# A change to a kernel

A Trainium2 kernel in raw Bass for eight cores. Each change is traced through the code before it is run; then its result is given, and at the end why.

## The inputs

The reference program's inputs, by name, type and shape, before any split over the cores:

~~~text
x: float32 [64, 128, 128]
ctx_1024: float32 [64, 120, 128]
_lenS2: int32 [64]
L0_attn_wq: float32 [128, 128]
L0_attn_wk: float32 [128, 128]
L0_attn_wv: float32 [128, 128]
L0_attn_out_w: float32 [128, 128]
L0_attn_out_b: float32 [128]
L0_xattn_W: float32 [128, 128]
L0_xattn_b: float32 [128]
L0_ffn_router_w: float32 [16, 128]
L0_ffn_bias: float32 [16]
L0_ffn_gate_w: float32 [16, 128, 128]
L0_ffn_up_w: float32 [16, 128, 128]
L0_ffn_down_w: float32 [16, 128, 128]
L0_ffn_sh_gate_w: float32 [128, 256]
L0_ffn_sh_up_w: float32 [128, 256]
L0_ffn_sh_down_w: float32 [256, 128]
~~~

## The kernel

This version passes the check below. Parts that the changes do not touch are left out, as marked.

~~~python
from contextlib import ExitStack
import concourse.bass as bass
from concourse import mybir
F32 = mybir.dt.float32
F32R = mybir.dt.float32r
BF16 = mybir.dt.bfloat16
I32 = mybir.dt.int32
ALU = mybir.AluOpType
ACT = mybir.ActivationFunctionType
AX = mybir.AxisListType
CORES = 8
BATCH, SEQ, DM = 64 // CORES, 128, 128
KEYS = 120
HEADS, HD = 16, 8
NB = 4
W = NB * SEQ
CHUNKS = BATCH // NB
HU = 4
UB = HEADS // HU
UNITS = BATCH * UB
EXPERTS, GROUPS, PICKED_GROUPS, PICKED = 16, 4, 2, 4
EPG = EXPERTS // GROUPS
SHARED = 2
ALL_E = EXPERTS + SHARED
TILE = 128 // HU
VC = HD + 1
PAIRS = [(0, 0), (0, 1), (0, 2), (1, 0), (1, 1), (2, 0)]
PARTS = 3
MASK_ROWS = SEQ // 2
ROW_GROUPS = len(PAIRS) + 1
BIAS_GROUP = len(PAIRS)
ROWS = MASK_ROWS + ROW_GROUPS * HD
FILLS = 4
EPS = 1e-5
ROUTE_SCALE = 2.5
XSCALE = float(DM) ** -0.5
SENTINEL, TAKEN = -3e38, 3e38
NEG = -1.0e13
EXPERT_ORDER = [EXPERTS, *range(EXPERTS - 1), EXPERTS + 1, EXPERTS - 1]
WARM = 15
THIRDS = 3
T_LAG, V_LAG = 2, 3
CHAIN = (("C1", 7), ("C2", 4), ("C3", 3), ("N2", 6), ("C4", 6), ("C5", 3), ("P2", 3), ("C6", 3), ("C7", 5), ("N3", 6))
LAST_CHAIN = (("C1", 7), ("C2", 4), ("C3", 3), ("N2", 6), ("C4", 6), ("C5", 5), ("P2", 6), ("C6", 4), ("C7", 3), ("N3", 8))
AFTER = (("L3", 6), ("R", 5), ("K0", 1), ("K1", 4), ("K2", 1), ("K3", 6))
LAST_AFTER = (("L3", 6), ("R", 3), ("K0", 1), ("K1", 5), ("K2", 5), ("K3", 5))
TAIL_TICKS = 1
ENTRY = (("A0 N1 A1", 0), ("A0", 1), ("AQ", 0), ("N1", 1), ("AK A3", 0), ("A1", 1), ("A4 AV", 0), ("W", 0))
BEHIND = {0: (("AQ", 1), ("AK", 1)), 1: (("A3", 1), ("AV", 1)), 2: (("A4", 1), ("W", 1)), 3: (("VW", 0), ("MK", 0), ("W", 2)),
          4: (("VW", 1),), 5: (("W", 3),), 7: (("W", 4),), 9: (("W", 5),)}
def schedule():
    order, second = [], []
# ... lines 53 to 55 left out
    def spread(steps, i):
        return [place for name, after in steps for place in [(None, i)] * (after - 1) + [(name, i)]]
    def tick():
        for chain in list(chains):
            step = chain.pop(0)
            if step[0]:
                order.append(step)
                if step[0] == "R":
                    m = step[1]
                    run = [("E", m * ALL_E)]
                    for i in range(ALL_E):
                        run += [("E", m * ALL_E + i + 1)] if i < ALL_E - 1 else []
                        run.append(("F", m * ALL_E + i))
                    experts.append(run)
            if not chain:
                chains.remove(chain)
    def expert(tail):
        if not experts:
            return
        run = experts[0]
        if run[0][0] == "E":
            order.append(run.pop(0))
            second.append(tail and len(second) % 2)
            tick()
        if run and run[0][0] == "F":
            order.append(run.pop(0))
        if not run:
            experts.pop(0)
    n = 0
    while n < UNITS + V_LAG or chains or experts:
        tail = n >= UNITS + V_LAG
        if n < UNITS:
            order.append(("S", n))
            order.extend(BEHIND.get(n, ()))
        tick()
        if T_LAG <= n < UNITS + T_LAG:
            order.append(("T", n - T_LAG))
        tick()
        expert(tail)
        tick()
        if V_LAG <= n < UNITS + V_LAG:
            v = n - V_LAG
            order.append(("V", v))
            if v % UB == UB - 1:
                g = v // UB
                last = g // NB == CHUNKS - 1
                chain = spread(LAST_CHAIN if last else CHAIN, g)
# ... lines 103 to 110 left out
ORDER, SECOND = schedule()
FIRST_E = ORDER.index(("E", 0))
OTHER = [n % 2 if ORDER.index(("T", n)) < FIRST_E else 0 for n in range(UNITS)]
class Signals:
    def __init__(self, nc, ctx):
        def sem(name):
            return ctx.enter_context(nc.semaphore(name))
        self.x_in = [sem(f"x_in{c}") for c in range(CHUNKS)]
        self.q_in, self.k_in, self.rows_in, self.late_in = (sem(f"{n}_in") for n in ("q", "k", "rows", "late"))
        self.c_in, self.gate_in, self.up_in, self.down_in = sem("c_in"), sem("gate_in"), sem("up_in"), sem("down_in")
        self.cleared = sem("cleared")
        self.high_ok, self.low_ok = sem("high_ok"), sem("low_ok")
        self.var1_ok, self.rstd1_ok, self.xn1_ok, self.xb_ok = sem("var1_ok"), sem("rstd1_ok"), sem("xn1_ok"), sem("xb_ok")
        self.xT_ps, self.xT_ok = sem("xT_ps"), sem("xT_ok")
        self.q_ps, self.k_ps, self.v_ps, self.rope_ok = sem("q_ps"), sem("k_ps"), sem("v_ps"), sem("rope_ok")
        self.q0_ok, self.k0_ok, self.q1_ok, self.k1_ok, self.q2_ok, self.k2_ok = (sem(f"{n}_ok") for n in ("q0", "k0", "q1", "k1", "q2", "k2"))
        self.qrest_ok, self.krest_ok = sem("qrest_ok"), sem("krest_ok")
        self.mask_in, self.filled = sem("mask_in"), [sem(f"filled{c}") for c in range(CHUNKS)]
        self.stack_in = [sem(f"stack_in{c}") for c in range(CHUNKS)]
        self.v_ok, self.vw_ps, self.vw_ok = sem("v_ok"), sem("vw_ps"), sem("vw_ok")
        self.s_ps, self.mx_ok, self.d_ok, self.t_ps = sem("s_ps"), sem("mx_ok"), sem("d_ok"), sem("t_ps")
        self.p_ok, self.pv_ps = sem("p_ok"), sem("pv_ps")
        self.uc_ok, self.c1_ps = sem("uc_ok"), sem("c1_ps")
        self.at_ok, self.c2_ps, self.atT_ok = sem("at_ok"), sem("c2_ps"), sem("atT_ok")
        self.c3_ps, self.x1_ok, self.xw_ok = sem("c3_ps"), sem("x1_ok"), sem("xw_ok")
        self.var2_ok, self.rstd2_ok, self.xn2_ok = sem("var2_ok"), sem("rstd2_ok"), sem("xn2_ok")
        self.c4_ps, self.xn2T_ok, self.c5_ps, self.sd_ok = sem("c4_ps"), sem("xn2T_ok"), sem("c5_ps"), sem("sd_ok")
        self.p2_ok, self.c6_ps, self.p2T_ok, self.c7_ps = sem("p2_ok"), sem("c6_ps"), sem("p2T_ok"), sem("c7_ps")
        self.x2_ok, self.var3_ok, self.rstd3_ok, self.xn3_ok = sem("x2_ok"), sem("var3_ok"), sem("rstd3_ok"), sem("xn3_ok")
        self.x3_ps, self.x3T_ok, self.x3_ok = sem("x3_ps"), sem("x3T_ok"), sem("x3_ok")
        self.r_ps, self.r_ok, self.comb_ok = sem("r_ps"), sem("r_ok"), sem("comb_ok")
        self.h_ps, self.u_ps, self.th_ok, self.a_ok = sem("h_ps"), sem("u_ps"), sem("th_ok"), sem("a_ok")
        self.g_ok, self.y_ps, self.ys_ok, self.acc_ok, self.out_ok = sem("g_ok"), sem("y_ps"), sem("ys_ok"), sem("acc_ok"), sem("out_ok")
        self.dve_step = sem("dve_step")
Q_COLS = ("ident", "wq", "wqs", "cosq", "sinq")
K_COLS = ("wk", "wks", "cosk", "sink", "wv")
LATE_COLS = ("wo", "wx", "nident", "rw", "kpos", "qpos", "before_g")
WIDTH = {"rw": EXPERTS, "kpos": KEYS, "qpos": 1, "before_g": GROUPS * GROUPS}
def columns(tile, names):
    parts, at = [], 0
    for name in names:
        parts.append(tile[:, at:at + WIDTH.get(name, 128)])
        at += WIDTH.get(name, 128)
    return parts
def width(names):
    return sum(WIDTH.get(name, 128) for name in names)
def decoder(nc, x, ctxT, lens, q_side, k_side, late, rows, gate, up, down, mask_rows, bias_rows, out):
    x_c = x.rearrange("(c b) s d -> c s b d", b=NB)
    out_c = out.rearrange("(c b) s d -> c s b d", b=NB)
    ctx = ExitStack()
    with ctx:
        def sb(name, shape, dt=F32):
            return ctx.enter_context(nc.sbuf_tensor(name, shape, dt))
        def ps(name):
            return ctx.enter_context(nc.psum_tensor(name, [128, W], F32))
        q_sb, k_sb, late_sb = sb("q_sb", [128, width(Q_COLS)]), sb("k_sb", [128, width(K_COLS)]), sb("late_sb", [128, width(LATE_COLS)])
        idf, w_q, w_qs, cos_q, sin_q = columns(q_sb, Q_COLS)
        w_k, w_ks, cos_k, sin_k, w_v = columns(k_sb, K_COLS)
        w_o, w_x, nidf, w_r, kpos, qpos, bef_g = columns(late_sb, LATE_COLS)
        rows_sb = sb("rows_sb", [128, 2 * DM + EXPERTS])
        bo_b, bx_b, rb_b = rows_sb[:, 0:DM], rows_sb[:, DM:2 * DM], rows_sb[:, 2 * DM:]
        ones_r = sb("ones_r", [128, 128], F32R)
        with nc.sbuf_tensor("gate_raw", [DM, ALL_E, 128], F32) as gate_raw, nc.sbuf_tensor("up_raw", [DM, ALL_E, 128], F32) as up_raw:
            pass
        gate_l, up_l = sb("gate_l", [DM, ALL_E, 128], F32R), sb("up_l", [DM, ALL_E, 128], F32R)
        gate_h, up_h = sb("gate_h", [DM, ALL_E, 128], F32R), sb("up_h", [DM, ALL_E, 128], F32R)
        w_d = sb("w_d", [128, ALL_E, DM])
        mhalf = sb("mhalf", [128, NB])
# ... lines 179 to 181 left out
        veps1, rstd1 = sb("veps1", [128, NB]), sb("rstd1", [128, NB])
        xn1, xn1T = sb("xn1", [SEQ, NB, DM]), sb("xn1T", [DM, CHUNKS, W])
        rope_b = sb("rope_b", [128, W])
        qr, kr = sb("qr", [128, W]), sb("kr", [128, W])
        split = sb("split", [128, PARTS, 2, W], BF16)
        stacks = [sb(f"stacks{c}", [128, HEADS, 2, W], BF16) for c in range(CHUNKS)]
        Qs, Ks = [t[:, :, 0] for t in stacks], [t[:, :, 1] for t in stacks]
        mask_sb = sb("mask_sb", [MASK_ROWS, 2, SEQ], BF16)
        Vs = sb("Vs", [SEQ, CHUNKS, NB, HEADS, VC])
        mx = sb("mx", [128, 2, HU])
        Dm = sb("Dm", [128, 2, HU, SEQ], F32R)
        PT = sb("PT", [128, 2, W])
        ctxs = sb("ctxs", [DM, BATCH, KEYS])
        len_i, len_f = sb("len_i", [128, BATCH], I32), sb("len_f", [128, BATCH])
        kmask, qmask = sb("kmask", [128, BATCH, KEYS]), sb("qmask", [128, BATCH])
        VWs = sb("VWs", [KEYS, CHUNKS, W])
        Uc = sb("Uc", [128, W])
        rsum, at, atT = sb("rsum", [128, 2, HEADS]), sb("at", [SEQ, 2, DM]), sb("atT", [DM, 2, SEQ])
        x1, xw = sb("x1", [SEQ, BATCH, DM]), sb("xw", [SEQ, BATCH, DM])
        x2 = xw
        stats, mv, veps, rstd = sb("stats", [128, 2, 6]), sb("mv", [128, 2, 2]), sb("veps", [128, 2]), sb("rstd", [128, 2])
# ... lines 203 to 223 left out
        pS, pT, pV, pX0, pX1, pH, pU, pY = (ps(n) for n in ("pS", "pT", "pV", "pX0", "pX1", "pH", "pU", "pY"))
        pX = (pX0, pX1)
        R_BANK = (pY,) * (CHUNKS - 1) + (pX[(BATCH - 1) % 2],)
        H_BANK, U_BANK, Y_BANK = (pH, pS), (pU, pT), (pY, pV)
        S_BANK, T_BANK = (pS, pH), (pT, pU)
        def unit_before(n):
            same = [k for k in range(n) if OTHER[k] == OTHER[n]]
            return same[-1] if same else None
        def third(i):
            return slice(i % THIRDS * ALL_E // THIRDS, (i % THIRDS + 1) * ALL_E // THIRDS)
        def before(e):
            same = [k for k in range(e) if SECOND[k] == SECOND[e]]
            return same[-1] if same else None
        s = Signals(nc, ctx)
        block = ctx.enter_context(nc.Block())
        STACKED = 16 * (1 + 2 * len(PAIRS))
        def group_rows(g):
            first = MASK_ROWS + g
            return slice(first, first + ROW_GROUPS * (HD - 1) + 1, ROW_GROUPS)
        def fill(engine_copy, c, k, part):
            heads = slice(part * HEADS // FILLS, (part + 1) * HEADS // FILLS)
            dst = stacks[c][0:MASK_ROWS, heads, k].rearrange("p h (b t) -> p h b t", b=NB)
            src = mask_sb[:, k, :].unsqueeze(1).unsqueeze(1).broadcast_to([MASK_ROWS, HEADS // FILLS, NB, SEQ])
            engine_copy(dst, src).then_inc(s.filled[c], 1)
        @block.sync
        def _(sp):
            def bias(c):
                sp.dma_start(stacks[c][group_rows(BIAS_GROUP)], bias_rows).then_inc(s.stack_in[c], 16)
            def stack(c, k, p):
                for g, of in enumerate(PAIRS):
                    if of[k] == p:
                        sp.dma_start(stacks[c][group_rows(g), :, k], split[:, p, k]).then_inc(s.stack_in[c], 16)
            sp.dma_start(xl[:, 0], x_c[0]).then_inc(s.x_in[0], 16)
            sp.dma_start(q_sb[:, :], q_side).then_inc(s.q_in, 16)
            sp.dma_start(mask_sb[:, :, :], mask_rows).then_inc(s.mask_in, 16)
            sp.dma_start(xl[:, 1], x_c[1]).then_inc(s.x_in[1], 16)
            sp.dma_start(k_sb[:, :], k_side).then_inc(s.k_in, 16)
            bias(0)
            sp.dma_start(late_sb[:, :], late).then_inc(s.late_in, 16)
            sp.dma_start(rows_sb[:, :], rows.unsqueeze(0).broadcast_to([128, rows.shape[0]])).then_inc(s.rows_in, 16)
            sp.dma_start(gate_raw[:, :, :], gate).then_inc(s.gate_in, 16)
            for c in range(CHUNKS):
                for p, (q_ok, k_ok) in enumerate(((s.q0_ok, s.k0_ok), (s.q1_ok, s.k1_ok), (s.q2_ok, s.k2_ok))):
                    sp.wait_ge(q_ok, c + 1)
                    stack(c, 0, p)
                    sp.wait_ge(k_ok, c + 1)
                    stack(c, 1, p)
                if c == 0:
                    bias(1)
                    sp.dma_start(len_i[:, :], lens.unsqueeze(0).broadcast_to([128, BATCH])).then_inc(s.c_in, 16)
                    sp.dma_start(ctxs[:, :, :], ctxT.rearrange("b d k -> d b k")).then_inc(s.c_in, 16)
                    sp.dma_start(up_raw[:, :, :], up).then_inc(s.up_in, 16)
                    sp.dma_start(w_d[:, :, :], down).then_inc(s.down_in, 16)
            for m in range(CHUNKS):
                sp.wait_ge(s.acc_ok, (m + 1) * ALL_E)
                sp.dma_start(out_c[m], x2[:, m * NB:(m + 1) * NB, :]).then_inc(s.out_ok, 16)
            sp.wait_ge(s.out_ok, 16 * CHUNKS)
        @block.gpsimd
        def _(pool):
            pool.memset(ones_r[:, :].bitcast(F32), 1.0).then_inc(s.cleared, 1)
            pool.memset(mhalf[:, :], -0.5).then_inc(s.cleared, 1)
            def power(dst, var):
                return pool.tensor_tensor(dst, var, mhalf[:, 0:var.shape[1]], ALU.pow)
            for step, i in ORDER:
# ... lines 288 to 300 left out
                if step == "A3":
                    pool.wait_ge(s.q0_ok, c + 1)
                    pool.tensor_tensor(qr[:, :], qr[:, :], split[:, 0, 0], ALU.subtract).then_inc(s.qrest_ok, 1)
                if step == "A4":
                    pool.wait_ge(s.q1_ok, c + 1)
                    pool.tensor_tensor(split[:, 2, 0], qr[:, :], split[:, 1, 0], ALU.subtract).then_inc(s.q2_ok, 1)
                    if c == 0:
                        for k in range(2):
                            for part in range(FILLS):
                                fill(pool.tensor_copy, 1, k, part)
                        pool.wait_ge(s.rows_in, 16)
                    pool.wait_ge(s.xn1_ok, c + 1)
                    pool.tensor_tensor(xb[:, c], xl[:, c], bo_b.unsqueeze(1).broadcast_to([128, NB, DM]), ALU.add).then_inc(s.xb_ok, 1)
                if step == "S":
                    if i == 0:
                        pool.wait_ge(s.late_in, 16)
                    pool.wait_ge(s.mx_ok, i + 1)
                    if i >= 2:
                        pool.wait_ge(s.t_ps, i - 1)
                    pool.tensor_tensor(Dm[:, i % 2], nidf.unsqueeze(1).broadcast_to([128, HU, SEQ]),
                                       mx[:, i % 2, :].unsqueeze(2).broadcast_to([128, HU, SEQ]), ALU.mult).then_inc(s.d_ok, 1)
                if step == "C3":
                    pool.wait_ge(s.var2_ok, i + 1)
                    power(rstd[:, g:g + 1], veps[:, g:g + 1]).then_inc(s.rstd2_ok, 1)
                    pool.wait_ge(s.x1_ok, i + 1)
                    pool.tensor_tensor(xw[:, i, :], x1[:, i, :], bx_b, ALU.add).then_inc(s.xw_ok, 1)
                if step == "C7":
                    pool.wait_ge(s.var3_ok, i + 1)
                    power(rstd[:, g:g + 1], veps[:, g:g + 1]).then_inc(s.rstd3_ok, 1)
                if step == "F":
# ... lines 331 to 339 left out
        def _(act):
            def copy(dst, src, signal):
                act.activation(dst, src, ACT.Copy).then_inc(signal, 1)
            act.wait_ge(s.mask_in, 16)
            for part in range(3):
                fill(lambda dst, src: act.activation(dst, src, ACT.Copy), 0, 0, part)
            for step, i in ORDER:
# ... lines 347 to 355 left out
                if step == "A3":
                    if c > 0:
                        act.wait_ge(s.stack_in[c - 1], STACKED)
                    act.wait_ge(s.rope_ok, 2 * c + 1)
                    copy(split[:, 0, 0], qr[:, :], s.q0_ok)
                    act.wait_ge(s.rope_ok, 2 * c + 2)
                    copy(split[:, 0, 1], kr[:, :], s.k0_ok)
                if step == "A4":
                    act.wait_ge(s.qrest_ok, c + 1)
                    copy(split[:, 1, 0], qr[:, :], s.q1_ok)
                    act.wait_ge(s.krest_ok, c + 1)
                    copy(split[:, 1, 1], kr[:, :], s.k1_ok)
                if step == "VW":
                    act.wait_ge(s.vw_ps, c + 1)
                    copy(VWs[:, c], pX1[0:KEYS, :], s.vw_ok)
                if step == "T":
                    act.wait_ge(s.t_ps, i + 1)
                    if i >= 2:
                        act.wait_ge(s.pv_ps, i - 1)
                    act.activation(PT[:, i % 2, :], T_BANK[OTHER[i]][:, :], ACT.Exp).then_inc(s.p_ok, 1)
                if step == "V" and i % UB == UB - 1:
                    act.wait_ge(s.pv_ps, i + 1)
                    if i // UB > 0:
                        act.wait_ge(s.c1_ps, i // UB)
                    copy(Uc[:, :], pV[:, :], s.uc_ok)
                if step == "C2":
                    act.wait_ge(s.c2_ps, i + 1)
                    copy(atT[:, g], pX[g][:, 0:SEQ], s.atT_ok)
                if step == "C4":
                    act.wait_ge(s.c4_ps, i + 1)
                    copy(xn2T[:, g], pX[g][:, 0:SEQ], s.xn2T_ok)
                if step == "P2":
                    act.wait_ge(s.sd_ok, i + 1)
                    act.activation(P2[:, g], sd[:, g], ACT.Exp, scale=XSCALE, accum_out=sum2[:, g:g + 1]).then_inc(s.p2_ok, 1)
                if step == "C6":
                    act.wait_ge(s.c6_ps, i + 1)
# ... lines 392 to 402 left out
                if step == "R":
                    act.wait_ge(s.r_ps, c + 1)
                    logits = R_BANK[c][:, 0:NB * EXPERTS].rearrange("p (b e) -> p b e", b=NB)
                    act.activation(rth[:, :, :], logits, ACT.Tanh, scale=0.5).then_inc(s.r_ok, 1)
                    act.activation(rex[:, :, :], logits, ACT.Exp, scale=-1.0).then_inc(s.r_ok, 1)
                if step == "E":
                    act.wait_ge(s.h_ps, i + 1)
                    if i >= 2:
                        act.wait_ge(s.g_ok, i - 1)
                    act.activation(th[:, i % 2, :], H_BANK[SECOND[i]][:, :], ACT.Tanh, scale=0.5).then_inc(s.th_ok, 1)
                if step == "F":
                    m, place = divmod(i, ALL_E)
# ... lines 415 to 427 left out
        def _(dve):
            steps = [0]
            def link(ins):
                steps[0] += 1
                ins.then_inc(s.dve_step, 1)
                dve.wait_ge(s.dve_step, steps[0])
            def moments(src, st, mean_var, var, signal):
                rows_n = src.shape[1]
                for q in range(rows_n):
                    last = dve.bn_stats(st[:, q, :], src[:, q, :])
                link(last)
                for q in range(rows_n):
                    last = dve.bn_aggr(mean_var[:, q, :], st[:, q, :])
                link(last)
                dve.tensor_scalar(var, mean_var[:, :, 1], EPS, None, ALU.add).then_inc(signal, 1)
            def normalise(dst, src, mean_var, dev, signal):
                for q in range(src.shape[1]):
                    last = dve.tensor_scalar(dst[:, q, :], src[:, q, :], mean_var[:, q, 0:1], dev[:, q:q + 1], ALU.subtract, ALU.mult)
                last.then_inc(signal, 1)
            def by_batch(tile):
                return tile.unsqueeze(1).broadcast_to([128, NB, SEQ])
            for step, i in ORDER:
# ... lines 450 to 465 left out
                if step in ("AQ", "AK"):
                    k = int(step == "AK")
                    ready, cos, sin, r, plain, swapped = ((s.q_ps, cos_q, sin_q, qr, pU, pY), (s.k_ps, cos_k, sin_k, kr, pX0, pX1))[k]
                    dve.wait_ge(ready, c + 1)
                    if c > 0:
                        dve.wait_ge((s.q2_ok, s.k2_ok)[k], c)
                    three = [t[:, :].rearrange("p (b t) -> p b t", b=NB) for t in (r, rope_b, plain, swapped)]
                    dve.tensor_tensor(three[0], three[2], by_batch(cos), ALU.mult)
                    if c + k > 0:
                        dve.wait_ge(s.rope_ok, 2 * c + k)
                    link(dve.tensor_tensor(three[1], three[3], by_batch(sin), ALU.mult))
                    dve.tensor_tensor(r[:, :], r[:, :], rope_b[:, :], ALU.add).then_inc(s.rope_ok, 1)
                if step == "A3":
                    dve.wait_ge(s.k0_ok, c + 1)
                    dve.tensor_tensor(kr[:, :], kr[:, :], split[:, 0, 1], ALU.subtract).then_inc(s.krest_ok, 1)
                if step == "A4":
                    dve.wait_ge(s.k1_ok, c + 1)
                    if c == 0:
                        dve.wait_ge(s.krest_ok, 1)
                    dve.tensor_tensor(split[:, 2, 1], kr[:, :], split[:, 1, 1], ALU.subtract).then_inc(s.k2_ok, 1)
                if step == "W":
                    raw, hi, lo = ((gate_raw, gate_h, gate_l), (up_raw, up_h, up_l))[i // THIRDS]
                    dve.wait_ge(s.high_ok, i + 1)
                    dve.tensor_tensor(lo[:, third(i), :], raw[:, third(i), :], hi[:, third(i), :].bitcast(F32), ALU.subtract).then_inc(s.low_ok, 1)
                if step == "MK":
                    dve.wait_ge(s.c_in, 32)
                    dve.wait_ge(s.late_in, 16)
                    link(dve.tensor_copy(len_f[:, :], len_i[:, :]))
                    link(dve.tensor_tensor(qmask[:, :], qpos.broadcast_to([128, BATCH]), len_f[:, :], ALU.is_ge))
                    for q in range(BATCH):
                        last = dve.tensor_scalar(kmask[:, q, :], kpos, len_f[:, q:q + 1], NEG, ALU.is_ge, ALU.mult)
                    link(last)
                if step == "S":
                    dve.wait_ge(s.s_ps, i + 1)
                    if i >= 2:
                        dve.wait_ge(s.d_ok, i - 1)
                    dve.reduce_max(mx[:, i % 2, :], S_BANK[OTHER[i]][:, :].rearrange("p (j k) -> p j k", j=HU), AX.X).then_inc(s.mx_ok, 1)
                if step == "C1":
                    dve.wait_ge(s.c1_ps, i + 1)
                    heads = pX[g][:, :].rearrange("p (h d) -> p h d", d=TILE)
                    link(dve.reciprocal(rsum[:, g, :], heads[:, :, HD]))
                    dve.tensor_tensor(at[:, g].rearrange("p (h d) -> p h d", d=HD), heads[:, :, 0:HD],
                                      rsum[:, g, :].unsqueeze(2).broadcast_to([128, HEADS, HD]), ALU.mult).then_inc(s.at_ok, 1)
                if step == "C3":
                    dve.wait_ge(s.c3_ps, i + 1)
                    dve.wait_ge(s.xb_ok, i // NB + 1)
                    dve.tensor_tensor(x1[:, i, :], pX[g][:, 0:DM], xb[:, i // NB, i % NB, :], ALU.add).then_inc(s.x1_ok, 1)
                    dve.wait_ge(s.x1_ok, i + 1)
                    moments(x1[:, i:i + 1, :], stats[:, one], mv[:, one], veps[:, one], s.var2_ok)
# ... lines 515 to 517 left out
                if step == "C5":
                    dve.wait_ge(s.c5_ps, i + 1)
                    link(dve.scalar_tensor_tensor(sm[:, g], kmask[:, i, :], qmask[:, i:i + 1], pX[g][:, 0:KEYS], ALU.mult, ALU.add))
                    link(dve.reduce_max(smax[:, one], sm[:, g], AX.X))
                    dve.tensor_scalar(sd[:, g], sm[:, g], smax[:, one], None, ALU.subtract).then_inc(s.sd_ok, 1)
                if step == "C6":
                    dve.wait_ge(s.p2_ok, i + 1)
                    link(dve.reciprocal(rsum2[:, one], sum2[:, one]))
                if step == "C7":
                    dve.wait_ge(s.c7_ps, i + 1)
                    dve.wait_ge(s.xw_ok, i + 1)
                    dve.scalar_tensor_tensor(x2[:, i, :], pX[g][:, 0:DM], rsum2[:, one], xw[:, i, :], ALU.mult, ALU.add).then_inc(s.x2_ok, 1)
                    dve.wait_ge(s.x2_ok, i + 1)
                    moments(x2[:, i:i + 1, :], stats[:, one], mv[:, one], veps[:, one], s.var3_ok)
# ... lines 532 to 534 left out
                if step == "L3":
                    dve.wait_ge(s.x3T_ok, 2 * c + 2)
                    dve.tensor_tensor(x3l[:, c], x3T[:, :, :].rearrange("p b t -> p (b t)"), x3h[:, c].bitcast(F32), ALU.subtract).then_inc(s.x3_ok, 1)
                if step[0] == "K":
                    chosen = choice[:, :, 0:EXPERTS]
# ... lines 540 to 584 left out
                if step == "E":
                    dve.wait_ge(s.th_ok, i + 1)
                    dve.scalar_tensor_tensor(act_a[:, i % 2, :], th[:, i % 2, :], 1.0, H_BANK[SECOND[i]][:, :], ALU.add, ALU.mult).then_inc(s.a_ok, 1)
                    dve.wait_ge(s.a_ok, i + 1)
                    dve.wait_ge(s.u_ps, i + 1)
                    if i >= 2:
                        dve.wait_ge(s.y_ps, i - 1)
                    dve.scalar_tensor_tensor(gb[:, i % 2, :], act_a[:, i % 2, :], 0.5, U_BANK[SECOND[i]][:, :], ALU.mult, ALU.mult).then_inc(s.g_ok, 1)
        @block.tensor
        def _(pe):
            def transpose(dst, src):
                return pe.transpose(dst, src, idf)
# ... lines 597 to 600 left out
            for step, i in ORDER:
# ... lines 602 to 613 left out
                if step in ("AQ", "AK"):
# ... lines 615 to 619 left out
                    if c > 0:
                        pe.wait_ge(s.rope_ok, 2 * (c - 1) + 1 + int(step == "AK"))
                    pe.matmul(bank[:, :], plain, xn1T[:, c], start=True, stop=True)
                    pe.matmul(other[:, :], swapped, xn1T[:, c], start=True, stop=True).then_inc(done, 1)
                if step == "AV":
                    if c > 0:
                        pe.wait_ge(s.v_ok, c)
                    for q in range(NB):
                        last = pe.matmul(pV[:, q * SEQ:(q + 1) * SEQ], xn1T[:, c, q * SEQ:(q + 1) * SEQ], w_v, start=True, stop=True)
                    last.then_inc(s.v_ps, 1)
                if step == "VW":
                    if c == 0:
                        pe.wait_ge(s.c_in, 32)
                        pe.wait_ge(s.late_in, 16)
                        pe.wait_ge(s.rope_ok, 2 * CHUNKS)
                    else:
                        pe.wait_ge(s.vw_ok, c)
                    for q in range(NB):
                        last = pe.matmul(pX1[0:KEYS, q * DM:(q + 1) * DM], ctxs[:, c * NB + q, :], w_x, start=True, stop=True)
                    last.then_inc(s.vw_ps, 1)
                if step == "S":
                    if i == 1:
                        pe.wait_ge(s.xT_ok, CHUNKS)
                    if i % (NB * UB) == 0:
                        pe.wait_ge(s.stack_in[i // (NB * UB)], STACKED)
                        pe.wait_ge(s.filled[i // (NB * UB)], 2 * FILLS)
                    bank, past = S_BANK[OTHER[i]], unit_before(i)
                    if past is not None:
                        pe.wait_ge(s.mx_ok, past + 1)
                    for j in range(HU):
                        h = u * HU + j
                        last = pe.matmul(bank[:, j * SEQ:(j + 1) * SEQ], Qs[b // NB][0:ROWS, h, seq], Ks[b // NB][0:ROWS, h, seq], start=True, stop=True)
                    last.then_inc(s.s_ps, 1)
                if step == "T":
                    pe.wait_ge(s.d_ok, i + 1)
                    if i == 1:
                        pe.wait_ge(s.rope_ok, 2 * CHUNKS - 1)
                    bank, past = T_BANK[OTHER[i]], unit_before(i)
                    if past is not None:
                        pe.wait_ge(s.p_ok, past + 1)
                    heads = bank[:, :].rearrange("p (j q) -> p j q", j=HU)
                    pe.matmul(heads, ones_r[:, :], Dm[:, i % 2], start=True, stop=False)
                    for j in range(HU):
                        h = u * HU + j
                        last = pe.matmul(bank[:, j * SEQ:(j + 1) * SEQ], Ks[b // NB][0:ROWS, h, seq], Qs[b // NB][0:ROWS, h, seq], start=False, stop=j == HU - 1)
                    last.then_inc(s.t_ps, 1)
                if step == "V":
                    pe.wait_ge(s.p_ok, i + 1)
                    if i % (NB * UB) == 0:
                        pe.wait_ge(s.v_ok, i // (NB * UB) + 1)
                    if u == 0 and b > 0:
                        pe.wait_ge(s.uc_ok, b)
                    for j in range(HU):
                        last = pe.matmul(pV[j * TILE:j * TILE + VC, u * SEQ:(u + 1) * SEQ], Vs[:, b // NB, b % NB, u * HU + j, :],
                                         PT[:, i % 2, j * SEQ:(j + 1) * SEQ], start=True, stop=True)
                    last.then_inc(s.pv_ps, 1)
                if step == "C1":
                    pe.wait_ge(s.uc_ok, i + 1)
                    if i == 0:
                        pe.wait_ge(s.vw_ok, CHUNKS)
                    if i >= 2:
                        pe.wait_ge(s.x2_ok, i - 1)
                    for q in range(UB):
                        last = transpose(pX[g][:, q * SEQ:(q + 1) * SEQ], Uc[:, q * SEQ:(q + 1) * SEQ])
                    last.then_inc(s.c1_ps, 1)
                if step == "C2":
                    pe.wait_ge(s.at_ok, i + 1)
                    transpose(pX[g][:, 0:SEQ], at[:, g]).then_inc(s.c2_ps, 1)
                if step == "C3":
                    pe.wait_ge(s.atT_ok, i + 1)
                    pe.matmul(pX[g][:, 0:DM], atT[:, g], w_o, start=True, stop=True).then_inc(s.c3_ps, 1)
                if step == "C4":
                    pe.wait_ge(s.xn2_ok, i + 1)
                    transpose(pX[g][:, 0:SEQ], xn2[:, g]).then_inc(s.c4_ps, 1)
                if step == "C5":
                    pe.wait_ge(s.xn2T_ok, i + 1)
                    pe.matmul(pX[g][:, 0:KEYS], xn2T[:, g], ctxs[:, i, :], start=True, stop=True).then_inc(s.c5_ps, 1)
                if step == "C6":
                    pe.wait_ge(s.p2_ok, i + 1)
                    transpose(pX[g][0:KEYS, 0:SEQ], P2[:, g]).then_inc(s.c6_ps, 1)
                if step == "C7":
                    pe.wait_ge(s.p2T_ok, i + 1)
                    pe.matmul(pX[g][:, 0:DM], P2T[:, g], VWs[:, i // NB, i % NB * DM:(i % NB + 1) * DM], start=True, stop=True).then_inc(s.c7_ps, 1)
                if step in ("L3", "R"):
                    bank = R_BANK[c]
# ... lines 705 to 717 left out
                if step == "E":
                    if i == 0:
                        pe.wait_ge(s.low_ok, 2 * THIRDS)
                        shared = max(n for n in range(UNITS) if OTHER[n])
                        pe.wait_ge(s.mx_ok, shared + 1)
                        pe.wait_ge(s.p_ok, shared + 1)
                    if place == 0:
                        pe.wait_ge(s.x3_ok, m + 1)
                    for banks, hi, lo, free, done, over in ((H_BANK, gate_h, gate_l, s.a_ok, s.h_ps, s.mx_ok), (U_BANK, up_h, up_l, s.g_ok, s.u_ps, s.p_ok)):
# ... lines 727 to 729 left out
                        elif SECOND[i]:
                            pe.wait_ge(over, UNITS)
                        pe.matmul(bank, lo[:, e, :], x3h[:, m], start=True, stop=False)
                        pe.matmul(bank, hi[:, e, :], x3l[:, m], start=False, stop=False)
                        pe.matmul(bank, hi[:, e, :], x3h[:, m], start=False, stop=True).then_inc(done, 1)
                if step == "F":
                    if i == 0:
                        pe.wait_ge(s.down_in, 16)
                        pe.wait_ge(s.r_ok, 2 * (CHUNKS - 1))
                    pe.wait_ge(s.g_ok, i + 1)
                    if past is not None:
                        pe.wait_ge(s.ys_ok, past + 1)
                    elif SECOND[i]:
                        pe.wait_ge(s.uc_ok, BATCH)
                    for q in range(NB):
                        last = pe.matmul(Y_BANK[SECOND[i]][:, q * SEQ:(q + 1) * SEQ], gb[:, i % 2, q * SEQ:(q + 1) * SEQ], w_d[:, e, :], start=True, stop=True)
                    last.then_inc(s.y_ps, 1)
BY_DIM = [h * HD + d for d in range(HD) for h in range(HEADS)]
def constants():
# ... lines 749 to 757 left out
    scale = f(1.0 / np.sqrt(HD))
    slopes = np.array([2.0 ** (-8.0 * (i + 1) / HEADS) for i in range(HEADS)], f)
    def parts(a):
        got = []
        for _ in range(PARTS):
            got.append(a.astype(bf))
            a = a - got[-1].astype(f)
        return np.stack(got)
    bias = parts(np.tile(slopes[:, None] * pos[None, :], (1, NB)))
    ones = np.ones_like(bias)
    half_bias = np.stack([np.concatenate([ones, -bias, np.zeros_like(bias[:2])]), np.concatenate([bias, ones, ones[:2]])], 2)
    first = 2 * np.arange(SEQ // 2, dtype=f)[:, None]
    mask_q = np.where(pos == first, f(2.0 ** 40), np.where(pos == first + 1, f(2.0 ** -43), f(0.0)))
    mask_k = np.where(pos == first, f(-2.0 ** -83), np.where(pos == first + 1, f(-1.0), np.where(pos > first, f(-2.0 ** 83), f(0.0))))
    ident = np.eye(128, dtype=f)
    return {
        "cosq": (cos * scale).astype(f), "sinq": (sin * scale).astype(f), "cosk": cos.astype(f), "sink": sin.astype(f),
        "ident": ident, "nident": -ident,
        "mask_rows": np.stack([mask_q, mask_k], 1).astype(bf), "bias_rows": half_bias,
        "kpos": np.tile(np.arange(KEYS, dtype=f), (128, 1)), "qpos": pos[:, None].copy(),
        "before_g": np.tile(np.tril(np.ones((GROUPS, GROUPS), f), -1).reshape(1, -1), (128, 1)),
    }
def kernel(**inputs):
    import numpy as np
    import concourse.bacc as bacc
    from concourse.bass_utils import run_bass_kernel_spmd
    a = {k: np.asarray(v) for k, v in inputs.items()}
    half = DM // 2
    def swapped(w):
        return np.concatenate([w[half:], w[:half]])[BY_DIM].T
    def by_row(routed, shared):
        return np.concatenate([routed.transpose(1, 0, 2), shared], 1)
    def split_shared(w):
        return w.reshape(DM, SHARED, DM)
# ... lines 792 to 808 left out
        for core in range(CORES)
    ]
    nc = bacc.Bacc("TRN2", target_bir_lowering=False, num_devices=1)
    args = [nc.dram_tensor(k, v.shape, mybir.dt.from_np(v.dtype), kind="ExternalInput").ap() for k, v in per_core[0].items()]
    args.append(nc.dram_tensor("out_dram", (BATCH, SEQ, DM), F32, kind="ExternalOutput").ap())
# ... lines 814 to 817 left out
~~~

## The check

Each version is built for the chip and then run in the instruction-level simulator with its race detector on. The run must end, and the outputs must be finite and agree with the reference within bounds. A version can fail by a data race, a semaphore race, a deadlock, NaN or inf, wrong values, a read of memory that it has not written, or a refusal by the build. The simulator fills memory that was never written with NaN and refuses most reads of bytes that still belong to an earlier tile.

## Change 1, to the kernel above

~~~diff
--- before.py
+++ after.py
@@ -39,7 +39,7 @@
 EXPERT_ORDER = [EXPERTS, *range(EXPERTS - 1), EXPERTS + 1, EXPERTS - 1]
 WARM = 15
 THIRDS = 3
-T_LAG, V_LAG = 2, 3
+T_LAG, V_LAG = 6, 7
 CHAIN = (("C1", 7), ("C2", 4), ("C3", 3), ("N2", 6), ("C4", 6), ("C5", 3), ("P2", 3), ("C6", 3), ("C7", 5), ("N3", 6))
 LAST_CHAIN = (("C1", 7), ("C2", 4), ("C3", 3), ("N2", 6), ("C4", 6), ("C5", 5), ("P2", 6), ("C6", 4), ("C7", 3), ("N3", 8))
 AFTER = (("L3", 6), ("R", 5), ("K0", 1), ("K1", 4), ("K2", 1), ("K3", 6))
@@ -87,6 +87,8 @@
         if n < UNITS:
             order.append(("S", n))
             order.extend(BEHIND.get(n, ()))
+        if n % UB == 0 and 0 < n <= UNITS:
+            order.append(("M", n // UB - 1))
         tick()
         if T_LAG <= n < UNITS + T_LAG:
             order.append(("T", n - T_LAG))
@@ -128,7 +130,8 @@
         self.mask_in, self.filled = sem("mask_in"), [sem(f"filled{c}") for c in range(CHUNKS)]
         self.stack_in = [sem(f"stack_in{c}") for c in range(CHUNKS)]
         self.v_ok, self.vw_ps, self.vw_ok = sem("v_ok"), sem("vw_ps"), sem("vw_ok")
-        self.s_ps, self.mx_ok, self.d_ok, self.t_ps = sem("s_ps"), sem("mx_ok"), sem("d_ok"), sem("t_ps")
+        self.s_ps, self.mx_ok, self.t_ps = sem("s_ps"), sem("mx_ok"), sem("t_ps")
+        self.mt_ps, self.nm_hi, self.nm_lo, self.nm_in = sem("mt_ps"), sem("nm_hi"), sem("nm_lo"), [sem(f"nm_in{g}") for g in range(2)]
         self.p_ok, self.pv_ps = sem("p_ok"), sem("pv_ps")
         self.uc_ok, self.c1_ps = sem("uc_ok"), sem("c1_ps")
         self.at_ok, self.c2_ps, self.atT_ok = sem("at_ok"), sem("c2_ps"), sem("atT_ok")
@@ -144,7 +147,7 @@
         self.dve_step = sem("dve_step")
 Q_COLS = ("ident", "wq", "wqs", "cosq", "sinq")
 K_COLS = ("wk", "wks", "cosk", "sink", "wv")
-LATE_COLS = ("wo", "wx", "nident", "rw", "kpos", "qpos", "before_g")
+LATE_COLS = ("wo", "wx", "rw", "kpos", "qpos", "before_g")
 WIDTH = {"rw": EXPERTS, "kpos": KEYS, "qpos": 1, "before_g": GROUPS * GROUPS}
 def columns(tile, names):
     parts, at = [], 0
@@ -166,7 +169,7 @@
         q_sb, k_sb, late_sb = sb("q_sb", [128, width(Q_COLS)]), sb("k_sb", [128, width(K_COLS)]), sb("late_sb", [128, width(LATE_COLS)])
         idf, w_q, w_qs, cos_q, sin_q = columns(q_sb, Q_COLS)
         w_k, w_ks, cos_k, sin_k, w_v = columns(k_sb, K_COLS)
-        w_o, w_x, nidf, w_r, kpos, qpos, bef_g = columns(late_sb, LATE_COLS)
+        w_o, w_x, w_r, kpos, qpos, bef_g = columns(late_sb, LATE_COLS)
         rows_sb = sb("rows_sb", [128, 2 * DM + EXPERTS])
         bo_b, bx_b, rb_b = rows_sb[:, 0:DM], rows_sb[:, DM:2 * DM], rows_sb[:, 2 * DM:]
         ones_r = sb("ones_r", [128, 128], F32R)
@@ -188,8 +191,8 @@
         Qs, Ks = [t[:, :, 0] for t in stacks], [t[:, :, 1] for t in stacks]
         mask_sb = sb("mask_sb", [MASK_ROWS, 2, SEQ], BF16)
         Vs = sb("Vs", [SEQ, CHUNKS, NB, HEADS, VC])
-        mx = sb("mx", [128, 2, HU])
-        Dm = sb("Dm", [128, 2, HU, SEQ], F32R)
+        mx = sb("mx", [128, 2, HEADS])
+        nm = sb("nm", [HEADS, 2, 2, SEQ], BF16)
         PT = sb("PT", [128, 2, W])
         ctxs = sb("ctxs", [DM, BATCH, KEYS])
         len_i, len_f = sb("len_i", [128, BATCH], I32), sb("len_f", [128, BATCH])
@@ -240,6 +243,8 @@
         def group_rows(g):
             first = MASK_ROWS + g
             return slice(first, first + ROW_GROUPS * (HD - 1) + 1, ROW_GROUPS)
+        def max_bank(b):
+            return pX[(b + 1) % 2 if b else 0][0:HEADS, W - SEQ:W]
         def fill(engine_copy, c, k, part):
             heads = slice(part * HEADS // FILLS, (part + 1) * HEADS // FILLS)
             dst = stacks[c][0:MASK_ROWS, heads, k].rearrange("p h (b t) -> p h b t", b=NB)
@@ -262,18 +267,27 @@
             sp.dma_start(late_sb[:, :], late).then_inc(s.late_in, 16)
             sp.dma_start(rows_sb[:, :], rows.unsqueeze(0).broadcast_to([128, rows.shape[0]])).then_inc(s.rows_in, 16)
             sp.dma_start(gate_raw[:, :, :], gate).then_inc(s.gate_in, 16)
-            for c in range(CHUNKS):
-                for p, (q_ok, k_ok) in enumerate(((s.q0_ok, s.k0_ok), (s.q1_ok, s.k1_ok), (s.q2_ok, s.k2_ok))):
-                    sp.wait_ge(q_ok, c + 1)
-                    stack(c, 0, p)
-                    sp.wait_ge(k_ok, c + 1)
-                    stack(c, 1, p)
-                if c == 0:
-                    bias(1)
-                    sp.dma_start(len_i[:, :], lens.unsqueeze(0).broadcast_to([128, BATCH])).then_inc(s.c_in, 16)
-                    sp.dma_start(ctxs[:, :, :], ctxT.rearrange("b d k -> d b k")).then_inc(s.c_in, 16)
-                    sp.dma_start(up_raw[:, :, :], up).then_inc(s.up_in, 16)
-                    sp.dma_start(w_d[:, :, :], down).then_inc(s.down_in, 16)
+            for step, i in ORDER:
+                if step == "A4":
+                    c = i
+                    for p, (q_ok, k_ok) in enumerate(((s.q0_ok, s.k0_ok), (s.q1_ok, s.k1_ok), (s.q2_ok, s.k2_ok))):
+                        sp.wait_ge(q_ok, c + 1)
+                        stack(c, 0, p)
+                        sp.wait_ge(k_ok, c + 1)
+                        stack(c, 1, p)
+                    if c == 0:
+                        bias(1)
+                        sp.dma_start(len_i[:, :], lens.unsqueeze(0).broadcast_to([128, BATCH])).then_inc(s.c_in, 16)
+                        sp.dma_start(ctxs[:, :, :], ctxT.rearrange("b d k -> d b k")).then_inc(s.c_in, 16)
+                        sp.dma_start(up_raw[:, :, :], up).then_inc(s.up_in, 16)
+                        sp.dma_start(w_d[:, :, :], down).then_inc(s.down_in, 16)
+                if step == "M":
+                    c, g = i // NB, i % 2
+                    seq = slice(i % NB * SEQ, (i % NB + 1) * SEQ)
+                    for part, ready in enumerate((s.nm_hi, s.nm_lo)):
+                        row = MASK_ROWS + (HD - 2 + part) * ROW_GROUPS + BIAS_GROUP
+                        sp.wait_ge(ready, i + 1)
+                        sp.dma_start(Qs[c][row:row + 1, :, seq], nm[:, g, part, :]).then_inc(s.nm_in[g], 16)
             for m in range(CHUNKS):
                 sp.wait_ge(s.acc_ok, (m + 1) * ALL_E)
                 sp.dma_start(out_c[m], x2[:, m * NB:(m + 1) * NB, :]).then_inc(s.out_ok, 16)
@@ -311,14 +325,6 @@
                         pool.wait_ge(s.rows_in, 16)
                     pool.wait_ge(s.xn1_ok, c + 1)
                     pool.tensor_tensor(xb[:, c], xl[:, c], bo_b.unsqueeze(1).broadcast_to([128, NB, DM]), ALU.add).then_inc(s.xb_ok, 1)
-                if step == "S":
-                    if i == 0:
-                        pool.wait_ge(s.late_in, 16)
-                    pool.wait_ge(s.mx_ok, i + 1)
-                    if i >= 2:
-                        pool.wait_ge(s.t_ps, i - 1)
-                    pool.tensor_tensor(Dm[:, i % 2], nidf.unsqueeze(1).broadcast_to([128, HU, SEQ]),
-                                       mx[:, i % 2, :].unsqueeze(2).broadcast_to([128, HU, SEQ]), ALU.mult).then_inc(s.d_ok, 1)
                 if step == "C3":
                     pool.wait_ge(s.var2_ok, i + 1)
                     power(rstd[:, g:g + 1], veps[:, g:g + 1]).then_inc(s.rstd2_ok, 1)
@@ -368,6 +374,11 @@
                 if step == "VW":
                     act.wait_ge(s.vw_ps, c + 1)
                     copy(VWs[:, c], pX1[0:KEYS, :], s.vw_ok)
+                if step == "M":
+                    act.wait_ge(s.mt_ps, i + 1)
+                    if i >= 2:
+                        act.wait_ge(s.nm_in[g], 32 * (i // 2))
+                    act.activation(nm[:, g, 0, :], max_bank(i), ACT.Copy, scale=-1.0).then_inc(s.nm_hi, 1)
                 if step == "T":
                     act.wait_ge(s.t_ps, i + 1)
                     if i >= 2:
@@ -496,10 +507,14 @@
                         last = dve.tensor_scalar(kmask[:, q, :], kpos, len_f[:, q:q + 1], NEG, ALU.is_ge, ALU.mult)
                     link(last)
                 if step == "S":
+                    b, u = divmod(i, UB)
                     dve.wait_ge(s.s_ps, i + 1)
-                    if i >= 2:
-                        dve.wait_ge(s.d_ok, i - 1)
-                    dve.reduce_max(mx[:, i % 2, :], S_BANK[OTHER[i]][:, :].rearrange("p (j k) -> p j k", j=HU), AX.X).then_inc(s.mx_ok, 1)
+                    if u == 0 and b >= 2:
+                        dve.wait_ge(s.mt_ps, b - 1)
+                    dve.reduce_max(mx[:, b % 2, u * HU:(u + 1) * HU], S_BANK[OTHER[i]][:, :].rearrange("p (j k) -> p j k", j=HU), AX.X).then_inc(s.mx_ok, 1)
+                if step == "M":
+                    dve.wait_ge(s.nm_hi, i + 1)
+                    dve.scalar_tensor_tensor(nm[:, g, 1, :], max_bank(i), -1.0, nm[:, g, 0, :], ALU.mult, ALU.subtract).then_inc(s.nm_lo, 1)
                 if step == "C1":
                     dve.wait_ge(s.c1_ps, i + 1)
                     heads = pX[g][:, :].rearrange("p (h d) -> p h d", d=TILE)
@@ -650,18 +665,26 @@
                         h = u * HU + j
                         last = pe.matmul(bank[:, j * SEQ:(j + 1) * SEQ], Qs[b // NB][0:ROWS, h, seq], Ks[b // NB][0:ROWS, h, seq], start=True, stop=True)
                     last.then_inc(s.s_ps, 1)
+                if step == "M":
+                    pe.wait_ge(s.mx_ok, (i + 1) * UB)
+                    if i == 0:
+                        pe.wait_ge(s.rope_ok, 2 * CHUNKS)
+                    if i == 2:
+                        pe.wait_ge(s.vw_ok, CHUNKS)
+                    if i >= 3:
+                        pe.wait_ge(s.at_ok, i - 2)
+                    transpose(max_bank(i), mx[:, i % 2, :]).then_inc(s.mt_ps, 1)
                 if step == "T":
-                    pe.wait_ge(s.d_ok, i + 1)
+                    if u == 0:
+                        pe.wait_ge(s.nm_in[b % 2], 32 * (b // 2 + 1))
                     if i == 1:
                         pe.wait_ge(s.rope_ok, 2 * CHUNKS - 1)
                     bank, past = T_BANK[OTHER[i]], unit_before(i)
                     if past is not None:
                         pe.wait_ge(s.p_ok, past + 1)
-                    heads = bank[:, :].rearrange("p (j q) -> p j q", j=HU)
-                    pe.matmul(heads, ones_r[:, :], Dm[:, i % 2], start=True, stop=False)
                     for j in range(HU):
                         h = u * HU + j
-                        last = pe.matmul(bank[:, j * SEQ:(j + 1) * SEQ], Ks[b // NB][0:ROWS, h, seq], Qs[b // NB][0:ROWS, h, seq], start=False, stop=j == HU - 1)
+                        last = pe.matmul(bank[:, j * SEQ:(j + 1) * SEQ], Ks[b // NB][0:ROWS, h, seq], Qs[b // NB][0:ROWS, h, seq], start=True, stop=True)
                     last.then_inc(s.t_ps, 1)
                 if step == "V":
                     pe.wait_ge(s.p_ok, i + 1)
@@ -675,6 +698,7 @@
                     last.then_inc(s.pv_ps, 1)
                 if step == "C1":
                     pe.wait_ge(s.uc_ok, i + 1)
+                    pe.wait_ge(s.nm_lo, min(i + 2, BATCH))
                     if i == 0:
                         pe.wait_ge(s.vw_ok, CHUNKS)
                     if i >= 2:
@@ -772,7 +796,7 @@
     ident = np.eye(128, dtype=f)
     return {
         "cosq": (cos * scale).astype(f), "sinq": (sin * scale).astype(f), "cosk": cos.astype(f), "sink": sin.astype(f),
-        "ident": ident, "nident": -ident,
+        "ident": ident,
         "mask_rows": np.stack([mask_q, mask_k], 1).astype(bf), "bias_rows": half_bias,
         "kpos": np.tile(np.arange(KEYS, dtype=f), (128, 1)), "qpos": pos[:, None].copy(),
         "before_g": np.tile(np.tril(np.ones((GROUPS, GROUPS), f), -1).reshape(1, -1), (128, 1)),
~~~

### Trace

1. Hunks in order.
- Lags become 6 and 7.
- `("M", n // UB - 1)` joins ORDER after S(n) for n = 4, 8, ..., 32.
- `d_ok` goes; `mt_ps`, `nm_hi`, `nm_lo`, `nm_in[2]` come.
- `nident` leaves LATE_COLS and the constants.
- `mx` becomes [128,2,16]; `Dm` is replaced by `nm` [16,2,2,128] bf16.
- `max_bank(b)` is columns 384:512, partitions 0:16, of pX0 or pX1.
- SP walks ORDER, with A4 stacking as before and M storing `nm` into Qs rows.
- Pool loses the Dm product.
- ACT M writes the high half, DVE M the low half; DVE S waits `mt_ps`.
- PE gains M, T loses the ones matmul, and C1 waits `nm_lo`.

2. Do the rows carry the right meaning? `row = MASK_ROWS + (HD - 2 + part) * ROW_GROUPS + BIAS_GROUP` gives 64+42+6 = 112 and 64+49+6 = 119, both below ROWS = 120. `half_bias` has zeros there on the Q side and ones on the K side. S therefore adds nothing, and T adds hi + lo = -max for each query. The DMA moves 16×128 elements into [1,16,128]; `stack` already moves [128,512] into [8,16,512]. Any rounding left in hi + lo is the same for all keys of a query and cancels in the normalisation. The values hold.

3. Does each T column still start correctly? Four matmuls now each use `start=True` on disjoint columns of a bank. The Trainium skill's PSUM page says `first_mm` clears bits and not data, and nothing accumulates afterwards. Earlier columns survive.

4. Operands. DVE M takes `max_bank(i)` from PSUM and `nm[:, g, 0, :]` from SBUF, so one tensor comes from PSUM. It writes bf16 to SBUF. ACT writes bf16 to SBUF. The transpose is fp32 [128,16] to [16,128]. All legal.

5. Buffer reuse of `mx` and `nm`. DVE S(8), b=2, waits `mt_ps` >= 1, so M0 has read slot 0. S(28), b=7, waits 6, which is M5 on slot 1. ACT M2 waits `nm_in[0]` >= 32, M4 waits 64, M7 waits `nm_in[1]` >= 96: full totals of both DMAs of every earlier batch of that slot. DVE follows through `nm_hi`, so `nm` low is covered too. T(0) waits 32, T(12) (b=3) waits 64, T(28) (b=7) waits 128. No partial count can meet these, because the next batch's DMAs are issued only after the previous total was reached.

6. Qs ordering. M(i) on PE waits `mx_ok` >= 4(i+1), so all S reads of batch i are complete before the store. Other batches use other `seq` columns. The bias write precedes through `stack_in[c]` >= STACKED in S. The T reads wait `nm_in`. Closed.

7. Deadlock? M0 stands at n=4 and T(0) at n=6; M7 at n=32 and T(28) at n=34. PE M(i) follows S(4i+4) and needs only DVE S(4i+3), which stands earlier. SP meets A4(1) behind S(2), before M0, and its `q*_ok`/`k*_ok` waits come from earlier steps. The removed waits leave no waiter on `d_ok`. No cycle appears. The definitions of `g`, `b`, `u` lie in left-out lines.

8. Which bank does each M use? M0 pX0, M1 pX0, M2 pX1, M3 pX0, M4 pX1, ..., M7 pX0. M0 waits `rope_ok` >= 4, so AK's pX0 is read out. M1 rewrites pX0 after `mx_ok` >= 8; DVE S(7) follows DVE M0 in its FIFO, and DVE M0 followed ACT's `nm_hi`. M2 waits `vw_ok` >= 2 for pX1. C1(0) waits `nm_lo` >= 2, covering M1; C1(1) waits 3, covering M2.

9. M3 in pX0 beside the chain of batch 0, also pX0. `pe.wait_ge(s.at_ok, i - 2)` waits 1, so columns 384:512 have been read by C1's DVE work. By bytes the chain then keeps to columns 0:128. But a bank is 2 KiB per partition, so `ps(name)` [128,512] F32 is one whole bank. The Trainium skill's PSUM page says two engines on one bank and 32-partition quadrant collide even at disjoint columns. `max_bank` lies in quadrant 0, which every chain step that touches pX uses. Is bank use ordered?

10. Place the steps. V(3) falls at n=10. CHAIN sums to C1 7, C2 11, C3 14, N2 20, C4 26 ticks. Part of the loop tail (lines 103 to 110) is left out. Three ticks per iteration are printed while no expert runs, and a fourth may be hidden at the end.
   - With four: tick 1 ends n=10, ticks 18-21 are n=15, M3 follows S(16), and tick 26 is the first of n=17. PE issues M3, T(10), V(9), S(17), C4(0). C3's DVE read is before S(15), so M3's write is safe. C4(0) waits only `xn2_ok` >= 1, set by N2, before M3 on DVE. T(10) waits `p_ok` >= 9, V(9) waits `p_ok` >= 10, and S(17), with alternating banks, waits `mx_ok` >= 16; none implies `nm_hi` or `nm_lo` of M3. So C4's `transpose(pX[g][:, 0:SEQ], xn2[:, g])` may write pX0 while ACT or DVE still reads `max_bank(3)`.
   - With three: M3 falls after tick 15. C3's DVE read of pX0 comes at tick 14, after S(15) on DVE, while PE M3 waits only `mx_ok` >= 16. PE may then write pX0 during that read.

11. Do later waits rescue it? `nm_in` is first waited for this batch at T(12), n=18, after C4(0) in the first layout. `nm_lo` is waited on PE only in C1. The pattern repeats: M4 meets batch 1 in pX1, M7 meets batch 4 in pX0. The old code kept pX[g] to one linked chain, so this unordered sharing is new.

12. Forecast: values, slots, semaphore totals and progress hold. The fault that stands is PE against ACT/DVE in one pX bank and quadrant, for M3 and later, with no semaphore between them. It needs a bank-level check; by bytes the columns are disjoint, and that leaves the chance of a pass. The expected first failure is a PSUM bank race.

Verdict before the run: it fails with a data race (chance of passing: 40 in 100).

### Result

The version failed with a data race.

~~~text
PsumBankConflict: PSUM bank conflict (core 0): Activation READ(pX0) and the earlier PE WRITE(pX0) both use PSUM bank 3, partitions 0-31, and nothing orders them: the earlier instruction is PE instruction #206 and engine Activation is only synchronized with PE instructions through #197.
Prior Instruction I-1978 :  PE Matmult wait:S[at_ok]>=1 out=[dt.float32@pX0_set+384:[[512, 16], [1, 128]]] in=[dt.float32@q_sb_set:[[640, 128], [1, 128]], dt.float32@mx_set+16:[[32, 128], [1, 16]]] start_tensor_calc=True stop_tensor_calc=True is_transpose=True tile_size=(128, 32) tile_position=(0, 0)  update:S[mt_ps]++1
Current Instruction I-418 : ACT Activation wait:S[c4_ps]>=1 out=[dt.float32@xn2T_set:[[256, 128], [1, 128]]] in=[dt.float32@pX0_set:[[512, 128], [1, 128]], 0, 1, 0] func=ActivationFunctionType.Copy  update:S[xn2T_ok]++1
~~~

## Trying a fix

Steps 9 and 12 found this sharing. `at_ok>=1` with `mx_set+16` is M3 (PE #206); `c4_ps>=1` is ACT C4(0), synchronized through #197. C4(0) thus precedes M3, unlike step 10's layouts. Chains own both pX banks; pS admits ordering every M against S alone.

~~~diff
--- before.py
+++ after.py
@@ -245,5 +245,5 @@
             return slice(first, first + ROW_GROUPS * (HD - 1) + 1, ROW_GROUPS)
         def max_bank(b):
-            return pX[(b + 1) % 2 if b else 0][0:HEADS, W - SEQ:W]
+            return pS[0:HEADS, W - SEQ:W]
         def fill(engine_copy, c, k, part):
             heads = slice(part * HEADS // FILLS, (part + 1) * HEADS // FILLS)
@@ -659,4 +659,6 @@
                         pe.wait_ge(s.stack_in[i // (NB * UB)], STACKED)
                         pe.wait_ge(s.filled[i // (NB * UB)], 2 * FILLS)
+                    if not OTHER[i] and i > UB:
+                        pe.wait_ge(s.nm_lo, (i - 1) // UB)
                     bank, past = S_BANK[OTHER[i]], unit_before(i)
                     if past is not None:
@@ -667,5 +669,5 @@
                     last.then_inc(s.s_ps, 1)
                 if step == "M":
-                    pe.wait_ge(s.mx_ok, (i + 1) * UB)
+                    pe.wait_ge(s.mx_ok, min((i + 1) * UB + 1, UNITS))
                     if i == 0:
                         pe.wait_ge(s.rope_ok, 2 * CHUNKS)
~~~

M(i) writes pS only after DVE has reduced S(4i+4), and the next S in pS waits `nm_lo` >= i+1, which follows both readers. The awaited steps stand earlier in ORDER, so no cycle appears. Experts reach pS after T(28), whose `nm_in` wait covers M7. The old pX waits stay and are harmless. The remaining risk is an early pS use in a left-out line, or another fault of the new lags that this one hid. Chance of passing: 85 in 100.

The patched version passed the check.

The pass confirms the pX sharing as the fault. Nothing ran on a chip. "S alone" is wrong: `H_BANK` also gives pS to experts, as the forecast notes. M7 waits 32, since S(32) does not exist. The patch cures it, giving up M's overlap with DVE's reduce of S(4i+4) and with the next S in pS. M's old pX waits and C1's `nm_lo` wait could go; untested.

## Why change 1 failed

The deciding rule is bank × 32-partition quadrant, from the message and the Trainium skill's PSUM page; disjoint columns do not help. Before the change, pX[g] held only the linked chain here, and `Dm` lay in SBUF. M3's `at_ok` wait clears only C1's reads. A chip can be harmed (not run): a TensorE write against a ScalarE read raises `PSUM_COLLISION`, and colliding reads mostly return wrong data.

The trace in hindsight. The forecast was right. Steps 9 and 10 decided it: one bank, quadrant 0, M3 against batch 0's chain, C4 named.

Step 10 has the pair reversed: "PE issues M3, T(10), V(9), S(17), C4(0)". Both its tick layouts guessed at left-out lines and put C4 after M3; the run had C4(0) first, with nothing ordering ACT's read of its result before M3's write. The three-tick layout's "PE M3 waits only `mx_ok` >= 16" also leaves out `at_ok` >= 1, which does not cover C3's read.

Step 7, "needs only DVE S(4i+3)": M0 also waits `rope_ok`, M2 `vw_ok` and M3 onward `at_ok`. "PE M(i) follows S(4i+4)" fails for M7, as does step 1's "after S(n)" at n = 32, since S(32) does not exist. Nor do all the counts SP waits for at A4(1) "come from earlier steps": `q1_ok`, `k1_ok`, `q2_ok` and `k2_ok` are raised in step A4 itself, by other engines, so progress still holds.

Step 11's repeats at M4 and M7 were not reported; the patched version moves every M to pS, so no run tested them in pX.

To carry over. When a change parks a small result in unused columns of a bank that a cross-engine chain uses, check that its write and its reads are ordered against every access by another engine to the same bank and 32-partition quadrant, earlier or later, whichever columns that access touches.
